# A change to a kernel

A Trainium2 kernel in Tile for eight cores. Each change is traced through the code before it is run; then its result is given, and at the end why.

## The inputs

From the reference program:

~~~python
kernel_name = 'mk_flamingo_gated_d1_seqx_r8_4a287d'
~~~

The reference program's inputs, by name, type and shape, before any split over the cores:

~~~text
x: bfloat16 [8, 128, 256]
ctx_2048: bfloat16 [8, 128, 256]
g_xattn: bfloat16 [1]
g_ffn: bfloat16 [1]
L0_xattn_ssm_kernel: bfloat16 [16, 256]
L0_xattn_D: bfloat16 [16]
L0_ffn_gating_w: bfloat16 [256, 8]
L0_ffn_w1: bfloat16 [8, 256, 1024]
L0_ffn_b1: bfloat16 [8, 1024]
L0_ffn_w2: bfloat16 [8, 1024, 256]
L0_ffn_b2: bfloat16 [8, 256]
~~~

## The kernel

This version passes the check below.

~~~python
from contextlib import ExitStack
import numpy as np
import ml_dtypes
from concourse import mybir
import concourse.bass as bass
BF = mybir.dt.bfloat16
F16 = mybir.dt.float16
F32 = mybir.dt.float32
U32 = mybir.dt.uint32
ALU = mybir.AluOpType
ACT = mybir.ActivationFunctionType
ALL = ("core_a", "core_b", "hbm")
CAP = 320
NT = 384
def input_shard_spec():
    return {
        "x": (None, ALL, None),
        "ctx_2048": (None, ALL, None),
        "L0_xattn_ssm_kernel": (ALL, None),
        "L0_xattn_D": (ALL,),
        "L0_ffn_w1": (ALL, None, None),
        "L0_ffn_b1": (ALL, None),
        "L0_ffn_w2": (ALL, None, None),
        "L0_ffn_b2": (ALL, None),
    }
def _consts():
    p = np.arange(128)
    return -(p[:, None] >= p[None, :]).astype(np.float32).astype(ml_dtypes.bfloat16)
def _consts16():
    iota = np.broadcast_to(np.arange(1, NT + 1, dtype=np.float32), (128, NT))
    eye = np.eye(128, dtype=np.float32)
    return np.concatenate([eye, iota], axis=1).astype(np.float16)
def _consts32():
    p = np.arange(128, dtype=np.float32)
    last = p % (CAP - 256) + 257
    cols = [p + 1, p + 129, last] + [np.full(128, i, np.float32) for i in range(8)]
    return np.stack(cols, axis=1).astype(np.float32)
def kernel(tc, ins, outs):
    with tc.manual_schedule():
        _body(tc, ins, outs)
def _body(tc, ins, outs):
    nc = tc.nc
    x, ctx = ins["x"], ins["ctx_2048"]
    kern, Dp = ins["L0_xattn_ssm_kernel"], ins["L0_xattn_D"]
    gw, w1, b1, w2, b2 = (ins["L0_ffn_" + k] for k in ("gating_w", "w1", "b1", "w2", "b2"))
    g1, g2 = ins["g_xattn"], ins["g_ffn"]
    out = outs[0]
    G = [list(range(8))]
    V, S, P, PE, SP = nc.vector, nc.scalar, nc.gpsimd, nc.tensor, nc.sync
    cbf = nc.inline_tensor(_consts(), name="cbf")
    c16 = nc.inline_tensor(_consts16(), name="c16")
    c32 = nc.inline_tensor(_consts32(), name="c32")
    with ExitStack() as es:
        sb = es.enter_context(tc.sbuf_pool(name="sb", bufs=1))
        ps = es.enter_context(tc.psum_pool(name="ps", bufs=1))
        def st(shape, dt, name):
            return sb.tile(shape, dt, name=name)
        def pw(shape, dt, name):
            return ps.tile(shape, dt, name=name, tag="w", bufs=4)
        def pz(shape, dt, name, tag):
            return pw(shape, dt, name) if tag == "w" else ps.tile(shape, dt, name=name, tag=tag)
        xs, cs = st([128, 256], BF, "xs"), st([128, 256], BF, "cs")
        ds = st([128, 2], BF, "ds")
        DI = st([128, 2, 128], BF, "DI")
        gs = st([128, 2], BF, "gs")
        K = st([128, 128], BF, "K")
        K16 = st([128, 128 + NT], F16, "K16")
        K32 = st([128, 11], F32, "K32")
        Wg = st([128, 2, 8], F16, "Wg")
        Tw = st([128, 512], BF, "Tw")
        Tw2 = st([128, 512], BF, "Tw2")
        kq = st([1, 2, 256], BF, "kq")
        tgI = st([128, 128], F16, "tgI")
        Wgt = st([128, 2, 8], F16, "Wgt")
        kp = st([1, 2, 256], BF, "kp")
        gt = st([128, 2, 8], BF, "gt")
        W1 = st([128, 2, 1024], BF, "W1")
        W1c = st([128, 2, 1024], BF, "W1c")
        cmb = st([128, 1024], BF, "cmb")
        TD = st([128, 128], BF, "TD")
        W2 = st([128, 8, 256], BF, "W2")
        b1r = st([8, 128], BF, "b1r")
        b2b = st([128, 256], BF, "b2b")
        ones = st([128, 128], BF, "ones")
        I = st([128, 128], BF, "I")
        eps = st([128, 1], F32, "eps")
        mean1 = st([128, 128], BF, "mean1")
        hT = st([128, 8, CAP], BF, "hT")
        dum = ps.tile([128, 512], F32, name="dum", tag="dum")
        wm = st([128, 512], BF, "wm")
        def warm(n, cols=512):
            for _ in range(n):
                PE.matmul(dum[:, 0:cols], wm[:, 0:128], wm[:, 0:cols], start=True, stop=True)
        P.memset(kp[:, :, 0:128], 0.0)
        V.memset(wm[:], 0.0)
        V.memset(ones[:], 1.0)
        S.preload_act_table_set("natural_log_exp_and_others")
        P.dma_start(out=kp[0:1, :, 128:256], in_=kern[:, 0:128].rearrange("(o h) l -> o h l", o=1))
        SP.dma_start(out=xs[:], in_=x[:, :, :].rearrange("b c l -> (b c) l"))
        SP.dma_start(out=cs[:], in_=ctx[:, :, :].rearrange("b c l -> (b c) l"))
        SP.dma_start(out=ds[:], in_=Dp[:].rearrange("(o h) -> o h", o=1).broadcast_to([128, 2]))
        SP.dma_start(out=gt[:], in_=gw[:, :].rearrange("(k p) e -> p k e", p=128))
        kps = kp[0:1, :, :]
        src = bass.AP(tensor=kps.tensor, offset=kps.offset + 128, ap=[list(kps.ap[0]), [-1, 128], [1, 384]])
        SP.dma_start(out=Tw[:, 0:384], in_=src)
        P.dma_start(out=gs[:, 0:1], in_=g1[:].rearrange("(o h) -> o h", o=1).broadcast_to([128, 1]))
        P.affine_select(I[:], ones[:], pattern=[[-1, 128]], compare_op=ALU.is_equal, fill=0.0, base=0, channel_multiplier=1)
        P.dma_start(out=kq[:], in_=kern[:, :].rearrange("(o h) l -> o h l", o=1))
        P.dma_start(out=gs[:, 1:2], in_=g2[:].rearrange("(o h) -> o h", o=1).broadcast_to([128, 1]))
        kqs = kq[0:1, :, :]
        src = bass.AP(tensor=kqs.tensor, offset=kqs.offset + 128, ap=[list(kqs.ap[0]), [-1, 128], [1, 384]])
        SP.dma_start(out=Tw2[:, 0:384], in_=src)
        TA, TB = (t[:].rearrange("p (h w) -> p h w", h=2)[:, :, 0:128] for t in (Tw, Tw2))
        SP.dma_start(out=W1[:], in_=w1[0, :, :].rearrange("(k p) h -> p k h", p=128))
        SP.dma_start(out=K32[:], in_=c32[:, :])
        SP.dma_start(out=K[:], in_=cbf[:, :])
        SP.dma_start(out=K16[:], in_=c16[:, :])
        V.memset(eps[:], 1e-5)
        V.memset(mean1[:], -1.0 / 256.0)
        gf = st([128, 2], F32, "gf")
        tg = st([128, 2], F32, "tg")
        oT = st([128, 2, 128], BF, "oT")
        def gate(k):
            g = slice(k, k + 1)
            V.tensor_scalar(gf[:, g], gf[:, g], 1.0, -0.5, ALU.add, ALU.mult)
            V.reciprocal(gf[:, g], gf[:, g])
            V.tensor_scalar(tg[:, g], gf[:, g], 1.0, None, ALU.add)
        bst = st([128, 6], F32, "bst")
        mv = st([128, 2], F32, "mv")
        rs = st([128, 1], F32, "rs")
        q = st([128, 256], BF, "q")
        cT = st([128, 2, 128], BF, "cT")
        xT = st([128, 2, 128], BF, "xT")
        qT = st([128, 2, 128], BF, "qT")
        def transposes(src_t):
            pt = pw([128, 2, 128], BF, "pt")
            for k in range(2):
                PE.transpose(pt[:, k, :], src_t[:, k * 128 : (k + 1) * 128], I[:])
            return pt
        warm(4)
        V.bn_stats(bst[:], xs[:])
        V.tensor_scalar(gf[:, 0:1], gs[:, 0:1], 30.0, 2.0, ALU.min, ALU.mult)
        S.activation(gf[:, 0:1], gf[:, 0:1], ACT.Exp)
        V.bn_aggr(mv[:], bst[:])
        gate(0)
        P.tensor_tensor(
            DI[:], I[:].unsqueeze(1).broadcast_to([128, 2, 128]), ds[:].unsqueeze(2).broadcast_to([128, 2, 128]), ALU.mult
        )
        mr = st([128, 8, 2], BF, "mr")
        xr = st([128, 8, 256], BF, "xr")
        nrr = st([128, 8, 1], F32, "nrr")
        wr = st([128, 8, 1], F32, "wr")
        PIECES = [(6, 2), (4, 2), (3, 1), (2, 1), (1, 1), (0, 1)]
        NP = len(PIECES)
        sd = [st([128, 8, 32 * n], BF, f"sd{k}") for k, (_, n) in enumerate(PIECES)]
        rv = [st([128, 8, 32 * n], BF, f"rv{k}") for k, (_, n) in enumerate(PIECES)]
        fw = [st([128, 2, 256], BF, f"fw{k}") for k in range(4)]
        fa = [fw[b0 // 2][:, b0 % 2 : b0 % 2 + n, :] for b0, n in PIECES]
        fo = [st([128, 32 * n], BF, f"fo{k}") for k, (_, n) in enumerate(PIECES)]
        xo = [st([128, 32 * n], BF, f"xo{k}") for k, (_, n) in enumerate(PIECES)]
        outs_all = [mr[:], xr[:], nrr[:], wr[:]] + [t[:] for t in rv + fw]
        cc = es.enter_context(tc.collective(replica_groups=G, shared_outs=outs_all, sems=10 + NP))
        def unmix(dst, pt):
            S.copy(dst[:].rearrange("p m (c b) -> p m c b", b=8), pt[:].rearrange("p m (b c) -> p m c b", b=8))
        unmix(cT, transposes(cs))
        S.activation(rs[:], mv[:, 1:2], ACT.Ln, bias=eps[:])
        S.activation(rs[:], rs[:], ACT.Exp, scale=-0.5)
        warm(2)
        ptx = transposes(xs)
        kv = [[st([128, 8, 8, 8], BF, f"kv{m}{h}") for h in range(2)] for m in range(2)]
        cTv = cT[:].rearrange("p m (h i b) -> p m h i b", h=2, b=8)
        def mkkv(m, h, eng):
            a = cTv[:, m, h].unsqueeze(2).broadcast_to([128, 8, 8, 8])
            bq = cTv[:, m, h].unsqueeze(1).broadcast_to([128, 8, 8, 8])
            eng.tensor_tensor(kv[m][h][:], a, bq, ALU.mult)
        mkkv(0, 0, V)
        V.tensor_scalar(q[:], xs[:], mv[:, 0:1], rs[:], ALU.subtract, ALU.mult)
        mkkv(1, 0, P)
        mkkv(0, 1, V)
        mkkv(1, 1, V)
        unmix(xT, ptx)
        unmix(qT, transposes(q))
        V.tensor_tensor(TD[:], TA[:, 0, :], DI[:, 0, :], ALU.add)
        qTv = qT[:].rearrange("p m (h i b) -> p m h i b", h=2, b=8)
        Pm = [st([128, 8, 2, 8, 8], BF, f"Pm{l}") for l in range(2)]
        ysb = [[st([128, 8, 8, 8], BF, f"ysb{l}{h}") for h in range(2)] for l in range(2)]
        own = {(0, 0): 4, (0, 1): 2, (1, 1): 2, (1, 0): 2}
        ytag = {(0, 0): ("x20", "x21"), (0, 1): ("w", "w"), (1, 1): ("w", "w"), (1, 0): ("dum", "w")}
        def rows(l, h, g):
            return slice(0, own[l, h]) if g == 0 else slice(own[l, h], 8)
        def kvf(m, h, r):
            return kv[m][h][:, r].rearrange("p i j b -> p (i j b)")
        def ytiles(l, h):
            y = {g: pz([128, (own[l, h], 8 - own[l, h])[g], 8, 8], F32, f"y{g}", ytag[l, h][g]) for g in (1, 0)}
            return [y[0], y[1]]
        def terms(l, h):
            if l == 0:
                return [(DI[:, h, :], 0), (TA[:, h, :], 0)]
            return ([(DI[:, h, :], 1), (TA[:, h, :], 1)] if h else [(TD[:], 1)]) + [(TB[:, h, :], 0)]
        def conv(l, h, part, y=None):
            y = y or ytiles(l, h)
            todo = terms(l, h)
            for k in part:
                a, m = todo[k]
                for g in range(2):
                    b = kvf(m, h, rows(l, h, g))
                    PE.matmul(y[g][:].rearrange("p i j b -> p (i j b)"), a, b, start=(k == 0), stop=(k == len(todo) - 1))
            return y
        def via_act(l, h, y):
            S.copy(ysb[l][h][:, rows(l, h, 1)], y[1][:])
        def qmul(l, h, g, y):
            r = rows(l, h, g)
            src = y[0][:] if g == 0 else ysb[l][h][:, r]
            qq = qTv[:, l, h, r].unsqueeze(2).broadcast_to([128, r.stop - r.start, 8, 8])
            V.tensor_tensor(Pm[l][:, r, h], src, qq, ALU.mult)
        y00 = conv(0, 0, (0,))
        y01 = conv(0, 1, (0,))
        y11 = conv(1, 1, (0,))
        S.mul(tgI[:], I[:], tg[:, 0:1])
        conv(0, 0, (1,), y00)
        conv(0, 1, (1,), y01)
        cm = dum[:, 0:8]
        PE.matmul(cm[:], mean1[:], gt[:, 0, :], start=True, stop=False)
        PE.matmul(cm[:], mean1[:], gt[:, 1, :], start=False, stop=True)
        ncs = st([128, 8], F32, "ncs")
        conv(1, 1, (1, 2), y11)
        qmul(0, 0, 0, y00)
        via_act(0, 0, y00)
        S.copy(ncs[:], cm[:])
        P.tensor_tensor(Wg[:], gt[:], ncs[:].unsqueeze(1).broadcast_to([128, 2, 8]), ALU.add)
        P.tensor_tensor(Wgt[:], Wg[:], tg[:, 0:1].unsqueeze(2).broadcast_to([128, 2, 8]), ALU.mult)
        qmul(0, 1, 0, y01)
        qmul(0, 0, 1, y00)
        via_act(0, 1, y01)
        x2 = [ps.tile([128, 128], F32, name=f"x2{k}", tag=f"x2{k}") for k in range(2)]
        lg = ps.tile([128, 8], F32, name="lg", tag="lg")
        for l in range(2):
            PE.matmul(x2[l][:], xT[:, l, :], I[:], start=True, stop=False)
            PE.matmul(lg[:], xT[:, l, :], Wg[:, l, :], start=(l == 0), stop=False)
        qmul(1, 1, 0, y11)
        qmul(0, 1, 1, y01)
        via_act(1, 1, y11)
        y10 = conv(1, 0, (0, 1))
        qmul(1, 1, 1, y11)
        qmul(1, 0, 0, y10)
        via_act(1, 0, y10)
        qmul(1, 0, 1, y10)
        xb = st([128, 256], BF, "xb")
        def lhs(l, i):
            return Pm[l][:, i].rearrange("p h j b -> p (h j b)")
        def project(l, steps):
            for what, i in steps:
                if what:
                    PE.matmul(x2[l][:], lhs(l, i), tgI[:], start=False, stop=(i == 7))
                else:
                    PE.matmul(lg[:], lhs(l, i), Wgt[:, l, :], start=False, stop=(l == 1 and i == 7))
        project(0, [(1, i) for i in range(8)] + [(0, i) for i in range(8)])
        S.copy(xb[:, 0:128], x2[0][:])
        project(1, [(w, i) for r in (range(2), range(2, 8)) for w in (0, 1) for i in r])
        cw = []
        for k in range(2):
            c = pw([128, 512], F32, "cw")
            for j in range(2):
                PE.matmul(c[:], mean1[:], W1[:, j, k * 512 : k * 512 + 512], start=(j == 0), stop=(j == 1))
            cw.append(c)
        bst2 = st([128, 2, 6], F32, "bst2")
        mv2 = st([128, 2], F32, "mv2")
        rs2 = st([128, 1], F32, "rs2")
        mx = st([128, 8], F32, "mx")
        ix = st([128, 8], U32, "ix")
        eq = st([128, 8, 2], BF, "eq")
        mk = st([128, 8], F32, "mk")
        io8 = K32[:, 3:11]
        oe = st([128, 3, 256], BF, "oe")
        V.bn_stats(bst2[:, 0, :], xb[:, 0:128])
        V.max(mx[:], lg[:])
        V.max_index(ix[:], mx[:], lg[:])
        V.bn_stats(bst2[:, 1, :], x2[1][:])
        V.tensor_tensor(
            eq[:],
            io8.unsqueeze(2).broadcast_to([128, 8, 2]),
            ix[:, 0:2].unsqueeze(1).broadcast_to([128, 8, 2]),
            ALU.is_equal,
        )
        V.bn_aggr(mv2[:], bst2[:])
        V.tensor_tensor(mk[:], eq[:, :, 0], eq[:, :, 1], ALU.add)
        S.copy(xb[:, 128:256], x2[1][:])
        S.activation(rs2[:], mv2[:, 1:2], ACT.Ln, bias=eps[:])
        S.activation(rs2[:], rs2[:], ACT.Exp, scale=-0.5)
        S.copy(W2[0:1, 0, 0:1], xb[0:1, 255:256])
        SP.dma_start(out=W2[:], in_=w2[0, :, :].rearrange("(k p) d -> p k d", p=128))
        S.copy(cmb[:, 0:512], cw[0][:])
        S.copy(cmb[:, 512:1024], cw[1][:])
        def center(c, eng):
            cc_ = slice(256 * c, 256 * c + 256)
            eng.tensor_tensor(W1c[:, :, cc_], W1[:, :, cc_], cmb[:, cc_].unsqueeze(1).broadcast_to([128, 2, 256]), ALU.add)
        V.tensor_scalar(gf[:, 1:2], gs[:, 1:2], 30.0, 2.0, ALU.min, ALU.mult)
        S.activation(gf[:, 1:2], gf[:, 1:2], ACT.Exp)
        gate(1)
        nb = st([128, 1], F32, "nb")
        E = st([128, 8], F32, "E")
        Sm = st([128, 1], F32, "Sm")
        E2 = st([128, 8], F32, "E2")
        den = st([128, 1], F32, "den")
        wt = st([128, 8, 1], F32, "wt")
        def weights():
            yield V.tensor_tensor(E2[:], E[:], mk[:], ALU.mult)
            yield V.reduce_sum(den[:], E2[:], axis=mybir.AxisListType.X)
            yield V.scalar_tensor_tensor(den[:], Sm[:], 1e-8, den[:], ALU.mult, ALU.add)
            yield V.reciprocal(den[:], den[:])
            yield V.tensor_scalar(wt[:, :, 0], E2[:], den[:], tg[:, 1:2], ALU.mult, ALU.mult)
        a2a, ag = "R p S f -> S p R f", "R p f -> S p R f"
        tok = "R (c b) S f -> S (R c) b f"
        def send(k, dst, src, **kw):
            return cc.remote_dma_broadcast_einops(dst[:], src[:], remote_sem=cc.sems[k], **kw)
        def sendf(k, dst, src, **kw):
            d = dst[:].rearrange("p b l -> p (b l)").rearrange("p (s f) -> p s f", s=8)
            return cc.remote_dma_broadcast_einops(d, src[:], remote_sem=cc.sems[k], local_sem=cc.sems[9 + NP], **kw)
        def recv(k, dst, n):
            cc.wait_inc(cc.sems[k], n, acquire=[dst[:]])
        xrv = xr[:].rearrange("p b (h f) -> p h b f", h=2)
        def sendx(h):
            return cc.remote_dma_broadcast_einops(
                xrv[:, h], xb[:, h * 128 : h * 128 + 128], remote_sem=cc.sems[1 + 3 * h], repeat="R (c b) f -> S (R c) b f", sizes={"b": 8}
            )
        P.dma_start(out=b1r[:], in_=b1[0, :].rearrange("(k p) -> k p", p=128))
        n1 = sendx(0)
        n0 = send(0, mr, eq, rearrange=tok, sizes={"b": 8})
        n2 = send(2, nrr, rs2, repeat="R (c b) f -> S (R c) b f", sizes={"b": 8})
        n4 = sendx(1)
        recv(0, mr, n0)
        I16, IO = K16[:, 0:128], K16[:, 128 : 128 + NT]
        incb = st([128, 8], BF, "incb")
        pe16 = st([128, 8], F16, "pe16")
        pos = st([128, 8], F32, "pos")
        ms = st([128, 8], F32, "ms")
        b1T = st([128, 8], F32, "b1T")
        posB = st([128, 1024], F16, "posB")
        pp = pw([128, 8], F32, "pp")
        V.tensor_tensor_scan(incb[:], mr[:, :, 0], mr[:, :, 1], 0.0, ALU.add, ALU.add)
        for k in range(2):
            PE.matmul(pp[:], K[:], mr[:, :, k], start=(k == 0), stop=False)
        PE.matmul(pp[:], ones[:], incb[:], start=False, stop=True)
        b1p = pw([128, 8], BF, "b1p")
        PE.transpose(b1p[:], b1r[:], I[0:8, 0:8])
        V.tensor_tensor(ms[:], mr[:, :, 0], mr[:, :, 1], ALU.add)
        V.scalar_tensor_tensor(pe16[:], pp[:], 1.0, ms[:], ALU.add, ALU.mult)
        V.scalar_tensor_tensor(pos[:], pp[:], 1.0, ms[:], ALU.add, ALU.mult)
        for hh in range(2):
            pr = ps.tile([128, 512], F32, name="pr", tag=f"x2{hh}")
            for r in range(4):
                rr = hh * 4 + r
                PE.matmul(pr[:, r * 128 : (r + 1) * 128], pe16[:, rr : rr + 1].broadcast_to([128, 128]), I16, start=True, stop=True)
            S.copy(posB[:, hh * 512 : hh * 512 + 512], pr[:])
        for c in range(4):
            center(c, P)
        P.dma_start(out=b2b[:], in_=b2[0:1, :].broadcast_to([128, 256]))
        cc.wait_inc(cc.sems[1], n1, acquire=[xrv[:, 0]])
        recv(2, nrr, n2)
        cc.wait_inc(cc.sems[4], n4, acquire=[xrv[:, 1]])
        wid = [min(CAP, 128 * b + 128) for b in range(8)]
        Dt = [st([128, wid[b]], BF, f"D{b}") for b in range(8)]
        pb = [pw([128, CAP], F32, f"pb{k}") for k in range(2)]
        wsteps = weights()
        order = [7, 6, 5, 4, 3, 2, 0, 1]
        for j, b in enumerate(order):
            V.tensor_scalar(Dt[b][:], IO[:, 0 : wid[b]], pos[:, b : b + 1], nrr[:, b, :], ALU.is_equal, ALU.mult)
        V.tensor_scalar(nb[:], mx[:, 0:1], rs2[:], -1.0, ALU.mult, ALU.mult)
        V.tensor_copy(b1T[:], b1p[:])
        def disp(j, k):
            b = order[j]
            PE.matmul(
                pb[k][:, 0 : wid[b]], xr[:, b, k * 128 : (k + 1) * 128], Dt[b][:], start=(j == 0), stop=(j == 7)
            )
        for k in range(2):
            disp(0, k)
            disp(1, k)
        for j in (2, 3):
            for k in range(2):
                disp(j, k)
        for k in range(2):
            for j in range(4, 8):
                disp(j, k)
        S.activation(E[:], lg[:], ACT.Exp, bias=nb[:], scale=rs2[:], accum_out=Sm[:])
        bT = st([128, 2, CAP], BF, "bT")
        V.tensor_copy(bT[:, 0, :], pb[0][:])
        S.copy(bT[:, 1, :], pb[1][:])
        pid = P.partition_id()
        xrf = xr[:].rearrange("p b l -> p (b l)")
        for k, (b0, n) in enumerate(PIECES):
            P.tensor_copy(xo[k][:], xrf[:, bass.ds(pid * (32 * n) + b0 * 256, 32 * n)])
        CT = st([128, 3, 1024], BF, "CT")
        b2T = st([128, 2], F32, "b2T")
        b2p = pz([128, 2], F32, "b2p", "dum")
        for k in range(2):
            PE.matmul(b2p[:, k : k + 1], b2b[0:1, k * 128 : k * 128 + 128], ones[0:1, 0:1], start=True, stop=True)
        S.copy(b2T[:], b2p[:])
        def chosen(k):
            V.tensor_scalar(CT[:, k, 128 * k :], posB[:, 128 * k :], K32[:, k : k + 1], None, ALU.is_equal)
        next(wsteps)
        chosen(0)
        next(wsteps)
        chosen(2)
        for _ in wsteps:
            pass
        n3 = send(3, wr, wt, rearrange=tok, sizes={"b": 8})
        recv(3, wr, n3)
        hps = {}
        def ffn1(m, k):
            if m not in hps:
                hps[m] = pz([128, CAP], F32, "hp", ("lg", "w", "w", "x20", "x21", "w", "w", "lg")[m])
            PE.matmul(hps[m][:], W1c[:, k, m * 128 : (m + 1) * 128], bT[:, k, :], start=(k == 0), stop=(k == 1))
        def relu(m):
            if m % 2 == 0:
                S.activation(hT[:, m, :], hps[m][:], ACT.Relu, bias=b1T[:, m : m + 1])
            else:
                V.tensor_scalar(hT[:, m, :], hps[m][:], b1T[:, m : m + 1], 0.0, ALU.add, ALU.max)
        for m in range(4):
            ffn1(m, 0)
        for m in range(4):
            ffn1(m, 1)
            relu(m)
        for m in range(4, 8):
            ffn1(m, 0)
            ffn1(m, 1)
            relu(m)
        chosen(1)
        def ffn2(s, ms=range(8), op=None):
            if op is None:
                op = pz([128, 256], F32, "op", ("w", "x21")[s])
            for m in ms:
                PE.matmul(op[:], hT[:, m, s * 128 : (s + 1) * 128], W2[:, m, :], start=(m == 0), stop=(m == 7))
            if ms[-1] == 7:
                V.tensor_tensor(oe[:, s, :], op[:], b2b[:], ALU.add)
            return op
        ffn2(0)
        for d in range(2):
            opT = pz([128, 64], F32, "opT", ("w", "x20")[d])
            for m in range(8):
                PE.matmul(opT[:], W2[:, m, d * 128 : d * 128 + 128], hT[:, m, 256:320], start=(m == 0), stop=(m == 7))
            both = oT[:, d, :].rearrange("p (o f) -> p o f", o=2)
            S.activation(both, opT[:].unsqueeze(1).broadcast_to([128, 2, 64]), ACT.Identity, bias=b2T[:, d : d + 1])
        oq = pz([128, 2, 128], BF, "oq", "dum")
        op1 = ffn2(1, range(0, 5))
        for d in range(2):
            PE.transpose(oq[:, d, :], oT[:, d, :], I[:])
        ffn2(1, range(5, 8), op1)
        S.copy(oe[:, 2, :], oq[:].rearrange("p d f -> p (d f)"))
        cps = {}
        def comb(b, ss):
            use = [s for s in (0, 2, 1) if s <= b]
            if b not in cps:
                cps[b] = pz([128, 256], F32, "cp", ("x21", "dum", "x20", "w", "w", "lg", "w", "w")[b])
            for s in ss:
                if s in use:
                    k = slice(64 * (b % 2), 64 * (b % 2) + 64) if s == 2 else slice(0, 128)
                    PE.matmul(
                        cps[b][:], CT[k, s, b * 128 : (b + 1) * 128], oe[k, s, :], start=(s == use[0]), stop=(s == use[-1])
                    )
        def scale(b):
            k = [i for i, (b0, n) in enumerate(PIECES) if b0 <= b < b0 + n][0]
            j = (b - PIECES[k][0]) * 256
            o = sd[k][:].rearrange("p s f -> p (s f)")[:, j : j + 256]
            if b % 2 == 0:
                S.mul(o, cps[b][:], wr[:, b, :])
            else:
                V.tensor_scalar(o, cps[b][:], wr[:, b, :], None, ALU.mult)
        def total(k):
            fp = pz([128, 32 * PIECES[k][1]], F32, "fp", "w")
            for r in range(8):
                PE.matmul(fp[:], I[:], rv[k][:, r, :], start=(r == 0), stop=(r == 7))
            V.tensor_tensor(fo[k][:], fp[:], xo[k][:], ALU.add)
        def out_piece(k):
            total(k)
            return sendf(5 + NP + PIECES[k][0] // 2, fa[k], fo[k], repeat=ag)
        def give(k):
            n = send(5 + k, rv[k], sd[k], rearrange=a2a, local_sem=cc.sems[9 + NP])
            recv(5 + k, rv[k], n)
        head = (7, 6, 5, 4)
        for ss in ([0], [2]):
            for b in head:
                comb(b, ss)
        for b in head:
            comb(b, [1])
            scale(b)
            if b % 2 == 0:
                give((7 - b) // 2)
        last = [b0 for b0, _ in PIECES]
        for b, s in ((3, 0), (2, 0), (3, 2), (2, 2), (3, 1)):
            comb(b, [s])
        for b in (3, 2, 1, 0):
            comb(b, {3: [], 2: [1]}.get(b, [0, 1]))
            scale(b)
            if b in last:
                give(last.index(b))
        incs = [0] * 4
        for k, (b0, n) in enumerate(PIECES):
            incs[b0 // 2] += out_piece(k)
            if b0 % 2 == 0:
                recv(5 + NP + b0 // 2, fw[b0 // 2], incs[b0 // 2])
        linc = nc.gpsimd.remote_dma_broadcast_local_sem_inc
        cc.wait_inc(cc.sems[9 + NP], 2 * NP * linc, acquire_for_writing=[t[:] for t in sd + fo], block_collective=True)
        for k in (3, 2, 1, 0):
            SP.dma_start(out=out[2 * k : 2 * k + 2, :, :].rearrange("b p l -> p b l"), in_=fw[k][:])
~~~

## The check

Each version is built for the chip and then run in the instruction-level simulator with its race detector on. The run must end, and the outputs must be finite and agree with the reference within bounds. A version can fail by a data race, a semaphore race, a deadlock, NaN or inf, wrong values, a read of memory that it has not written, or a refusal by the build. The simulator fills memory that was never written with NaN and refuses most reads of bytes that still belong to an earlier tile. Tile gives a tile its slot at its first write; tiles of one tag take their slots in the order in which the code first writes them, while other ready work may be reordered; a deadlock over slots is found when the kernel is built.

## Change 1, to the kernel above

~~~diff
--- before.py
+++ after.py
@@ -67,12 +67,10 @@
         K16 = st([128, 128 + NT], F16, "K16")
         K32 = st([128, 11], F32, "K32")
         Wg = st([128, 2, 8], F16, "Wg")
-        Tw = st([128, 512], BF, "Tw")
-        Tw2 = st([128, 512], BF, "Tw2")
-        kq = st([1, 2, 256], BF, "kq")
+        Th = [st([128, 256], BF, f"Th{h}") for h in range(2)]
         tgI = st([128, 128], F16, "tgI")
         Wgt = st([128, 2, 8], F16, "Wgt")
-        kp = st([1, 2, 256], BF, "kp")
+        kp = [st([1, 384], BF, f"kp{h}") for h in range(2)]
         gt = st([128, 2, 8], BF, "gt")
         W1 = st([128, 2, 1024], BF, "W1")
         W1c = st([128, 2, 1024], BF, "W1c")
@@ -91,30 +89,31 @@
         def warm(n, cols=512):
             for _ in range(n):
                 PE.matmul(dum[:, 0:cols], wm[:, 0:128], wm[:, 0:cols], start=True, stop=True)
-        P.memset(kp[:, :, 0:128], 0.0)
+        for h in range(2):
+            V.memset(kp[h][:, 0:128], 0.0)
         V.memset(wm[:], 0.0)
         V.memset(ones[:], 1.0)
         S.preload_act_table_set("natural_log_exp_and_others")
-        P.dma_start(out=kp[0:1, :, 128:256], in_=kern[:, 0:128].rearrange("(o h) l -> o h l", o=1))
+        for h in range(2):
+            P.dma_start(out=kp[h][0:1, 128:384], in_=kern[h : h + 1, :])
+        P.dma_start(out=gs[:, 0:1], in_=g1[:].rearrange("(o h) -> o h", o=1).broadcast_to([128, 1]))
         SP.dma_start(out=xs[:], in_=x[:, :, :].rearrange("b c l -> (b c) l"))
         SP.dma_start(out=cs[:], in_=ctx[:, :, :].rearrange("b c l -> (b c) l"))
         SP.dma_start(out=ds[:], in_=Dp[:].rearrange("(o h) -> o h", o=1).broadcast_to([128, 2]))
         SP.dma_start(out=gt[:], in_=gw[:, :].rearrange("(k p) e -> p k e", p=128))
-        kps = kp[0:1, :, :]
-        src = bass.AP(tensor=kps.tensor, offset=kps.offset + 128, ap=[list(kps.ap[0]), [-1, 128], [1, 384]])
-        SP.dma_start(out=Tw[:, 0:384], in_=src)
-        P.dma_start(out=gs[:, 0:1], in_=g1[:].rearrange("(o h) -> o h", o=1).broadcast_to([128, 1]))
         P.affine_select(I[:], ones[:], pattern=[[-1, 128]], compare_op=ALU.is_equal, fill=0.0, base=0, channel_multiplier=1)
-        P.dma_start(out=kq[:], in_=kern[:, :].rearrange("(o h) l -> o h l", o=1))
-        P.dma_start(out=gs[:, 1:2], in_=g2[:].rearrange("(o h) -> o h", o=1).broadcast_to([128, 1]))
-        kqs = kq[0:1, :, :]
-        src = bass.AP(tensor=kqs.tensor, offset=kqs.offset + 128, ap=[list(kqs.ap[0]), [-1, 128], [1, 384]])
-        SP.dma_start(out=Tw2[:, 0:384], in_=src)
-        TA, TB = (t[:].rearrange("p (h w) -> p h w", h=2)[:, :, 0:128] for t in (Tw, Tw2))
+        for h in range(2):
+            row = kp[h][0:1, :]
+            src = bass.AP(tensor=row.tensor, offset=row.offset + 128, ap=[list(row.ap[0]), [-1, 128], [1, 256]])
+            SP.dma_start(out=Th[h][:], in_=src)
+        TA, TB = ([t[:, k * 128 : k * 128 + 128] for t in Th] for k in range(2))
         SP.dma_start(out=W1[:], in_=w1[0, :, :].rearrange("(k p) h -> p k h", p=128))
         SP.dma_start(out=K32[:], in_=c32[:, :])
         SP.dma_start(out=K[:], in_=cbf[:, :])
         SP.dma_start(out=K16[:], in_=c16[:, :])
+        SP.dma_start(out=gs[:, 1:2], in_=g2[:].rearrange("(o h) -> o h", o=1).broadcast_to([128, 1]))
+        SP.dma_start(out=b1r[:], in_=b1[0, :].rearrange("(k p) -> k p", p=128))
+        SP.dma_start(out=b2b[:], in_=b2[0:1, :].broadcast_to([128, 256]))
         V.memset(eps[:], 1e-5)
         V.memset(mean1[:], -1.0 / 256.0)
         gf = st([128, 2], F32, "gf")
@@ -122,9 +121,12 @@
         oT = st([128, 2, 128], BF, "oT")
         def gate(k):
             g = slice(k, k + 1)
-            V.tensor_scalar(gf[:, g], gf[:, g], 1.0, -0.5, ALU.add, ALU.mult)
-            V.reciprocal(gf[:, g], gf[:, g])
-            V.tensor_scalar(tg[:, g], gf[:, g], 1.0, None, ALU.add)
+            V.tensor_scalar(gf[:, g], gs[:, g], 30.0, 2.0, ALU.min, ALU.mult)
+            S.activation(gf[:, g], gf[:, g], ACT.Exp)
+            yield
+            yield V.tensor_scalar(gf[:, g], gf[:, g], 1.0, -0.5, ALU.add, ALU.mult)
+            yield V.reciprocal(gf[:, g], gf[:, g])
+            yield V.tensor_scalar(tg[:, g], gf[:, g], 1.0, None, ALU.add)
         bst = st([128, 6], F32, "bst")
         mv = st([128, 2], F32, "mv")
         rs = st([128, 1], F32, "rs")
@@ -139,10 +141,7 @@
             return pt
         warm(4)
         V.bn_stats(bst[:], xs[:])
-        V.tensor_scalar(gf[:, 0:1], gs[:, 0:1], 30.0, 2.0, ALU.min, ALU.mult)
-        S.activation(gf[:, 0:1], gf[:, 0:1], ACT.Exp)
         V.bn_aggr(mv[:], bst[:])
-        gate(0)
         P.tensor_tensor(
             DI[:], I[:].unsqueeze(1).broadcast_to([128, 2, 128]), ds[:].unsqueeze(2).broadcast_to([128, 2, 128]), ALU.mult
         )
@@ -165,8 +164,9 @@
         unmix(cT, transposes(cs))
         S.activation(rs[:], mv[:, 1:2], ACT.Ln, bias=eps[:])
         S.activation(rs[:], rs[:], ACT.Exp, scale=-0.5)
+        ptx = transposes(xs)
         warm(2)
-        ptx = transposes(xs)
+        warm(1, 256)
         kv = [[st([128, 8, 8, 8], BF, f"kv{m}{h}") for h in range(2)] for m in range(2)]
         cTv = cT[:].rearrange("p m (h i b) -> p m h i b", h=2, b=8)
         def mkkv(m, h, eng):
@@ -177,10 +177,13 @@
         V.tensor_scalar(q[:], xs[:], mv[:, 0:1], rs[:], ALU.subtract, ALU.mult)
         mkkv(1, 0, P)
         mkkv(0, 1, V)
+        unmix(xT, ptx)
+        gate0 = gate(0)
+        next(gate0)
         mkkv(1, 1, V)
-        unmix(xT, ptx)
+        next(gate0)
         unmix(qT, transposes(q))
-        V.tensor_tensor(TD[:], TA[:, 0, :], DI[:, 0, :], ALU.add)
+        P.tensor_tensor(TD[:], TA[0], DI[:, 0, :], ALU.add)
         qTv = qT[:].rearrange("p m (h i b) -> p m h i b", h=2, b=8)
         Pm = [st([128, 8, 2, 8, 8], BF, f"Pm{l}") for l in range(2)]
         ysb = [[st([128, 8, 8, 8], BF, f"ysb{l}{h}") for h in range(2)] for l in range(2)]
@@ -195,8 +198,8 @@
             return [y[0], y[1]]
         def terms(l, h):
             if l == 0:
-                return [(DI[:, h, :], 0), (TA[:, h, :], 0)]
-            return ([(DI[:, h, :], 1), (TA[:, h, :], 1)] if h else [(TD[:], 1)]) + [(TB[:, h, :], 0)]
+                return [(DI[:, h, :], 0), (TA[h], 0)]
+            return ([(DI[:, h, :], 1), (TA[h], 1)] if h else [(TD[:], 1)]) + [(TB[h], 0)]
         def conv(l, h, part, y=None):
             y = y or ytiles(l, h)
             todo = terms(l, h)
@@ -216,7 +219,6 @@
         y00 = conv(0, 0, (0,))
         y01 = conv(0, 1, (0,))
         y11 = conv(1, 1, (0,))
-        S.mul(tgI[:], I[:], tg[:, 0:1])
         conv(0, 0, (1,), y00)
         conv(0, 1, (1,), y01)
         cm = dum[:, 0:8]
@@ -225,11 +227,14 @@
         ncs = st([128, 8], F32, "ncs")
         conv(1, 1, (1, 2), y11)
         qmul(0, 0, 0, y00)
+        next(gate0)
         via_act(0, 0, y00)
         S.copy(ncs[:], cm[:])
         P.tensor_tensor(Wg[:], gt[:], ncs[:].unsqueeze(1).broadcast_to([128, 2, 8]), ALU.add)
         P.tensor_tensor(Wgt[:], Wg[:], tg[:, 0:1].unsqueeze(2).broadcast_to([128, 2, 8]), ALU.mult)
         qmul(0, 1, 0, y01)
+        next(gate0)
+        S.mul(tgI[:], I[:], tg[:, 0:1])
         qmul(0, 0, 1, y00)
         via_act(0, 1, y01)
         x2 = [ps.tile([128, 128], F32, name=f"x2{k}", tag=f"x2{k}") for k in range(2)]
@@ -294,9 +299,8 @@
         def center(c, eng):
             cc_ = slice(256 * c, 256 * c + 256)
             eng.tensor_tensor(W1c[:, :, cc_], W1[:, :, cc_], cmb[:, cc_].unsqueeze(1).broadcast_to([128, 2, 256]), ALU.add)
-        V.tensor_scalar(gf[:, 1:2], gs[:, 1:2], 30.0, 2.0, ALU.min, ALU.mult)
-        S.activation(gf[:, 1:2], gf[:, 1:2], ACT.Exp)
-        gate(1)
+        for _ in gate(1):
+            pass
         nb = st([128, 1], F32, "nb")
         E = st([128, 8], F32, "E")
         Sm = st([128, 1], F32, "Sm")
@@ -323,7 +327,6 @@
             return cc.remote_dma_broadcast_einops(
                 xrv[:, h], xb[:, h * 128 : h * 128 + 128], remote_sem=cc.sems[1 + 3 * h], repeat="R (c b) f -> S (R c) b f", sizes={"b": 8}
             )
-        P.dma_start(out=b1r[:], in_=b1[0, :].rearrange("(k p) -> k p", p=128))
         n1 = sendx(0)
         n0 = send(0, mr, eq, rearrange=tok, sizes={"b": 8})
         n2 = send(2, nrr, rs2, repeat="R (c b) f -> S (R c) b f", sizes={"b": 8})
@@ -354,7 +357,6 @@
             S.copy(posB[:, hh * 512 : hh * 512 + 512], pr[:])
         for c in range(4):
             center(c, P)
-        P.dma_start(out=b2b[:], in_=b2[0:1, :].broadcast_to([128, 256]))
         cc.wait_inc(cc.sems[1], n1, acquire=[xrv[:, 0]])
         recv(2, nrr, n2)
         cc.wait_inc(cc.sems[4], n4, acquire=[xrv[:, 1]])
~~~

### Trace

1. The hunks in the diff's order.
 - Tiles: `Tw`, `Tw2`, `kq` and the old `kp` go; `Th` (two [128,256] BF) and `kp` (two [1,384] BF) come.
 - Head: two `V.memset` replace one `P.memset`; two kernel-row DMAs on the Pool queue; the `gs[:, 0:1]` load moves up; two Toeplitz loads fill `Th[h]`; `TA`, `TB` become lists.
 - Loads of `gs[:, 1:2]`, `b1r`, `b2b` move to SP, early.
 - `gate` becomes a generator that also holds the min/mult and the Exp; the early `gate(0)` goes.
 - `ptx = transposes(xs)` moves before `warm(2)`; `warm(1, 256)` is added.
 - `unmix(xT, ptx)` moves before `mkkv(1, 1, V)`; `gate0 = gate(0)` is stepped at four places; `TD` is made on Pool.
 - `terms` indexes the lists; `S.mul(tgI...)` moves after the fourth step of `gate0`.
 - `gate(1)` is drained in a for loop; the old Pool loads of `b1r` and `b2b` go.

2. Are the Toeplitz bytes right? `kp[h]` holds zeros at 0..127 and kernel row h at 128..383; 256 elements land in `128:384`. The source reads `128 - p + w`. For p=0 the first element is 128, which is kern[0], and the last is 383, kern[255]. For p=64, w=0 it is 64, a zero. For p=127 it runs from 1 to 256. The least index is 1 and the greatest 383, so nothing leaves the row of 384. `Th[h][p,w]` is therefore kern[w-p], zero for w<p. `TA[h]` is columns 0..127. `TB[h]` is columns 128..255, kern[128+w-p], indices 1..255. The old forms gave the same: flat index `128-p+256h+w`, with `kq` for the second half.

3. Who writes those bytes before the load? Both the memset and the row DMA precede the `Th` loads in the code, on the same tiles `kp[0]`, `kp[1]`. The partition comes from dim 0 with count 1, and the steps -1 and 1 stay inside one partition's row, as the Trainium skill's SBUF page on an operand's partitions requires.

4. Do the moved loads have readers before their writes? `gs[:, 0:1]` is written at the head and read by the first step of `gate0`, much later. `gs[:, 1:2]`, `b1r` and `b2b` are written at the head; they are read by `gate(1)`, by `PE.transpose(b1p[:], b1r[:], I[0:8, 0:8])`, and by the `b2p` matmul and `ffn2`. All of these come after. The DMAs only move bytes, with no cast, so the SP queue is legal for them.

5. Does the PSUM order hold? `pt` tiles use tag "w" with four slots. First writes run: `pt` of cs, `pt` of xs, `pt` of q, then the y tiles of tag "w". Moving `ptx` ahead of `warm` changes no order within the tag. `warm(1, 256)` writes `dum[:, 0:256]` with start and stop both set, and the only read of `dum` is through `cm = dum[:, 0:8]`, whose first matmul has start=True. That place closes.

6. `P.tensor_tensor(TD[:], TA[0], DI[:, 0, :], ALU.add)`: its operands are SBUF only, so Pool's lack of a PSUM port does not matter. `DI` is an earlier Pool instruction over all partitions with the same partition split, and `TA[0]` comes by DMA. `conv(1, 1, ...)` does not use `TD`; `conv(1, 0, (0, 1))` does, later in the code. This holds.

7. Now the generator. A call `gate(0)` executes nothing. The first `next` runs the min/mult from `gs` to `gf` and the Exp, and stops at the bare `yield`. The second runs `V.tensor_scalar(gf[:, g], gf[:, g], 1.0, -0.5, ALU.add, ALU.mult)` and stops. The third runs `V.reciprocal`. The fourth runs `V.tensor_scalar(tg[:, g], gf[:, g], 1.0, None, ALU.add)`. So `tg[:, 0:1]` is written at the fourth step and nowhere earlier.

8. Where does each step stand? First: right after `gate0 = gate(0)`, before `mkkv(1, 1, V)`. Second: after `mkkv(1, 1, V)`. Third: after `qmul(0, 0, 0, y00)`. Fourth: after `qmul(0, 1, 0, y01)`, followed by `S.mul(tgI[:], I[:], tg[:, 0:1])`. The read in `tgI` comes after the write.

9. Is `tgI` the only reader of `tg[:, 0:1]`? No. Between the third and fourth steps stands `P.tensor_tensor(Wgt[:], Wg[:], tg[:, 0:1].unsqueeze(2).broadcast_to([128, 2, 8]), ALU.mult)`. The code order is: third `next` (reciprocal into `gf`), `via_act(0, 0, y00)`, the `ncs` copy, `Wg`, `Wgt`, `qmul(0, 1, 0, y01)`, fourth `next` (writes `tg`). So `Wgt` reads `tg` before any instruction has written it.

10. Could something order the write ahead of it? Dependencies are taken from the access history as instructions are traced. At the trace of `Wgt`, tile `tg` has no writer, so no read-after-write edge is made. The later write of `tg` gets a write-after-read edge on `Wgt`, which holds it until the read is done. The other writer of `tg`, in `gate(1)`, takes column 1 and comes much later. In the old version `gate(0)` ran in full before `cc` was made, which covered `Wgt`; the move took that away. No schedule that keeps the dependency puts the write first.

11. What does the read meet? `tg` is a single [128,2] F32 tile in a pool with bufs=1, and `tg` has no slot before its first write, so the read has neither a value nor, strictly, an address given by a write. If it were carried out, the bytes would be NaN fill; that would go on into `Wgt`, `lg` and the routing. In either form the first event is the read of unwritten memory.

12. Remaining places: `for _ in gate(1): pass` runs all four steps, and `tg[:, 1:2]` is read later in `weights`. `kp`, `Th` shrink the space: per partition `Tw` and `Tw2` were 2048 bytes and `Th` is 1024; `kp` plus `kq` were 2048 and `kp` is now 1536. No semaphore index or count changes.

13. Weighing: the Toeplitz rewrite, the moved loads and the PSUM order hold. The one fault is `Wgt` reading `tg[:, 0:1]` one generator step too early, certain on every schedule. NaN downstream would be a consequence of it. The forecast is a failure by a read of memory never written.

Verdict before the run: it reads memory that it has not written, or goes out of bounds (chance of passing: 3 in 100).

### Result

The version read memory that it had not written, or went out of bounds.

~~~text
concourse.bass_interp.WorkerFailure: Worker process crashed during simulation: 1 (exit code 1), 2 (exit code 1), 3 (exit code 1), 4 (exit code 1), 5 (exit code 1), 6 (exit code 1), 7 (exit code 1), 8 (exit code 1)
Worker 1 raised RuntimeError: Attempt to read data for sbuf tensor tg_157 (id: 36) accessed memory that's uninitialized
(The other workers' errors are in this exception's `raised`, and on stderr.)
~~~

## Trying a fix

Step 9 names this fault: the message's sbuf tensor `tg_157` is `tg`, whose column 0 `Wgt` reads before the fourth `next(gate0)` writes it. The read must follow that write in the code, so `Wgt` moves below the step, leaving the Vector order as the change set it.

~~~diff
--- before.py
+++ after.py
@@ -232,7 +232,7 @@
         S.copy(ncs[:], cm[:])
         P.tensor_tensor(Wg[:], gt[:], ncs[:].unsqueeze(1).broadcast_to([128, 2, 8]), ALU.add)
-        P.tensor_tensor(Wgt[:], Wg[:], tg[:, 0:1].unsqueeze(2).broadcast_to([128, 2, 8]), ALU.mult)
         qmul(0, 1, 0, y01)
         next(gate0)
+        P.tensor_tensor(Wgt[:], Wg[:], tg[:, 0:1].unsqueeze(2).broadcast_to([128, 2, 8]), ALU.mult)
         S.mul(tgI[:], I[:], tg[:, 0:1])
         qmul(0, 0, 1, y00)
~~~

`Wgt` and `tgI` now both follow the fourth step, which writes `tg[:, 0:1]`. `Wgt` is first read in `project`, later in the code, and no other Pool instruction stands in the crossed lines, so Pool's order is unchanged. No tile, slot or count changes. What remains is a fault that the first one hid, in the new Toeplitz loads or the earlier transposes; their bytes and slot order check out, so a pass is likely. Chance of passing: 90 in 100.

The patched version passed the check.

The run confirms that the patched version passes, hence that no second fault shows behind the first under the check; it was not run on a chip. The patch cures the fault: the read gains the one dependency that its data needs, and no part of the change is given up. Raising the fourth `next(gate0)` above `Wgt` would also mend it, but would alter the Vector order. No run tested the other hunks one by one.

## Why change 1 failed

The deciding rule is the message's and the check's: memory must be written before it is read. Tile makes a read wait for its data only on a write already traced, so a later write is ordered behind the read. In the passing kernel `gate(0)` ran whole near the start, which protected the unchanged `Wgt` line.

A chip would be harmed too (not run): by the code's order `Wgt` would take whatever bytes lay there, and they reach the routing logits `lg` through `project`.

The trace in hindsight. The forecast was right, cause included. Step 9 decided it, by looking for readers besides `tgI`; step 10 holds as well.

Step 4 holds: the readers it names for `gs[:, 1:2]`, `b1r` and `b2b` all come after the moved loads. Step 12's sums recount correctly: 2048 to 1024 bytes, and 2048 to 1536.

Step 11's doubt about the slot is settled: the failure came in the simulation, as a read of uninitialized memory, so the build went through. Steps 2 to 6 are not tested by this failure, but the patched version keeps those lines and passed.

To carry over. When a helper that ran in one piece becomes a generator stepped at several places, find the step that writes each result and check that every reader of that result stands after it, not only the reader that was moved along with it.
